# A change to a kernel

A Trainium2 kernel in raw Bass. Each change is traced through the code before it is run; then its result is given, and at the end why.

## The kernel

This version passes the check below. Lines that stand in the diff are not repeated here, as marked.

~~~python
import concourse.bass as bass
from concourse import mybir
from contextlib import ExitStack
def lora_prompt_pool_kernel(
    nc: bass.Bass,
    x: bass.AP,
    prompt_type: bass.AP,
    language: bass.AP,
    lora_A: bass.AP,
    lora_B: bass.AP,
    lang_embed: bass.AP,
    W1: bass.AP,
    b1: bass.AP,
    v: bass.AP,
    out: bass.AP,
# ... lines 16 to 21 stand in the diff
    B, S, D = x.shape
    L, R, _ = lora_A.shape
    A = W1.shape[1]
    P = 128
    NS = S // P
    ND = D // P
    NT = 3
# ... lines 29 to 38 stand in the diff
    with ctx:
        def sb(name, shape, dt=fp32):
            return ctx.enter_context(nc.sbuf_tensor(name, shape, dt))
# ... lines 42 to 75 stand in the diff
        type_i = sb("type_i", [B, 1], i32)
# ... lines 77 to 83 stand in the diff
        parts = sb("parts", [P, S], bf16)
        zc = sb("zc", [P, 2, NS])
        rz = sb("rz", [P, 2, NS])
        bank = [ctx.enter_context(nc.psum_tensor(f"bank{i}", [P, 512], fp32)) for i in range(8)]
        xT_ps = [bank[0], bank[1]]
        proj_ps = [bank[2], bank[3]]
        lora_ps = [bank[4], bank[5]]
        score_ps = bank[6]
# ... lines 92 to 123 stand in the diff
            with eng.Fori(1, STEPS - 1) as i:
                for u in range(U):
                    body(i, u)
            for u in range(U):
# ... lines 128 to 136 stand in the diff
            over(sp, load)
            def store(i, u):
                b = i * U + u
                sp.wait_ge(o_ready, b + 1)
                sp.dma_start(out_v[bass.ds(b, 1), :, :, :].rearrange("b p c d -> (b p) c d"), o[:, u, :, :]
                             ).then_inc(stored[u], 16)
            over(sp, store)
            for u in range(U):
# ... lines 145 to 235 stand in the diff
                        last = nc.tensor.transpose(xT_ps[u % 2][:, c * S + s * P:c * S + (s + 1) * P],
                                                   x_in[:, u, s, c * P:(c + 1) * P], ident[:])
                last.then_inc(transposed, 1)
            def project(i, u):
# ... lines 240 to 275 stand in the diff
                last = nc.tensor.transpose(work_ps[0:B, s * P:(s + 1) * P], s_col[:, s, :], ident[:])
            last.then_inc(s_row_done, 1)
            pe.wait_ge(max_ready, 1)
# ... lines 279 to 286 stand in the diff
                for s in range(NS):
                    last = nc.tensor.matmul(arg_ps[u % 2][:, s * S:(s + 1) * S],
                                            pick[:, bass.ds(b, 1), :].rearrange("p a n -> p (a n)"),
                                            parts[:], start=False, stop=(s == NS - 1))
# ... lines 291 to 361 stand in the diff
            def link(ins):
                chain[0] += 1
# ... lines 364 to 457 stand in the diff
    import numpy as _np
    import concourse.bacc as _bacc
    from concourse import mybir as _mybir
    from concourse.bass_utils import run_bass_kernel_spmd as _run
    nc = _bacc.Bacc("TRN2", target_bir_lowering=False, num_devices=1)
    arrays, args = {}, []
    for name in _INS:
        a = _np.ascontiguousarray(inputs[name])
        arrays[f"in_{name}"] = a
        args.append(nc.dram_tensor(f"in_{name}", a.shape, _mybir.dt.from_np(a.dtype), kind="ExternalInput").ap())
    out = nc.dram_tensor("out", inputs["x"].shape, _mybir.dt.float32, kind="ExternalOutput").ap()
    lora_prompt_pool_kernel(nc, *args, out)
    r = _run(nc, [arrays], core_ids=[0])
    return r.results[0]["out"]
~~~

## The check

Each version is built for the chip and then run in the instruction-level simulator with its race detector on. The run must end, and the outputs must be finite and agree with the reference within bounds. A version can fail by a data race, a semaphore race, a deadlock, NaN or inf, wrong values, a read of memory that it has not written, or a refusal by the build. The simulator fills memory that was never written with NaN and refuses most reads of bytes that still belong to an earlier tile.

## Change 1, to the kernel above

~~~diff
--- before.py
+++ after.py
@@ -16,6 +16,7 @@
 ):
     fp32 = mybir.dt.float32
     bf16 = mybir.dt.bfloat16
+    f32r = mybir.dt.float32r
     i32 = mybir.dt.int32
     ALU = mybir.AluOpType
     ACT = mybir.ActivationFunctionType
@@ -29,10 +30,19 @@
     U = 4
     STEPS = B // U
     T0 = A
-    M = A + R
-    DZ = D + 1
+    REP = 3
+    TL = T0 + (REP - 1) * R
+    M = T0 + REP * R
+    K = M + 2
+    DZ = D + 2
     NEG = -1e30
     LOWEST = -3e38
+    LOG2E = 1.4426950408889634
+    ROUND = 12582912.0
+    LN2_HI = 0.693359375
+    LN2_LO = -2.12194440e-4
+    LN2 = 0.6931471805599453
+    NUDGE = 6e-5
     x_v = x.rearrange("b (c p) d -> b p c d", p=P)
     out_v = out.rearrange("b (c p) d -> b p c d", p=P)
     ctx = ExitStack()
@@ -42,34 +52,45 @@
         def sem(name):
             return ctx.enter_context(nc.semaphore(name))
         x_in = sb("x_in", [P, U, NS, D])
-        x1 = sb("x1", [P, B, NS, DZ + 1])
+        x1 = sb("x1", [P, B, NS, DZ])
         xT = sb("xT", [P, 2, ND, S])
-        tanh = sb("tanh", [A, 2, S])
-        tT = sb("tT", [P, 2, S])
-        pT = sb("pT", [P, 2, NS, S])
+        tanh = sb("tanh", [A, U, S])
+        tT = sb("tT", [P, U, S], f32r)
+        q = sb("q", [P, U, NS, S], f32r)
+        y = sb("y", [P, U, NS, DZ])
+        yh = sb("yh", [P, U, NS, DZ], f32r)
+        yl = sb("yl", [P, U, NS, DZ], f32r)
         o = sb("o", [P, U, NS, D])
-        wall = sb("wall", [P, L, ND * M + D])
-        wsel = sb("wsel", [P, 2, ND * M + D])
+        wall = sb("wall", [P, L, ND, M])
+        wallB = sb("wallB", [P, L, D])
+        wsel = sb("wsel", [P, U, ND, M])
+        wselB = sb("wselB", [P, U, D], f32r)
         mask = sb("mask", [P, NT, NS, S], bf16)
         pick = sb("pick", [P, B, P], bf16)
+        picked = sb("picked", [P, B])
         ident = sb("ident", [P, P])
         identb = sb("identb", [P, P], bf16)
         ones = sb("ones", [P, P])
         lA = sb("lA", [R, L, D])
         lAn = sb("lAn", [L * R, D])
-        lB = sb("lB", [P, L, ND, R])
+        lB = sb("lB", [P, L * ND, R])
+        lBx = sb("lBx", [P, L * ND, P])
+        hB = sb("hB", [P, L * D], f32r)
+        rB = sb("rB", [P, L * D])
         w1 = sb("w1", [P, ND, A])
         G = sb("G", [R, L, A])
         b1r = sb("b1r", [1, A])
         v_sb = sb("v_sb", [A, 1])
         emb = sb("emb", [L, D])
-        embT = sb("embT", [P, ND, L])
+        embT = sb("embT", [P, L, ND])
         biasL = sb("biasL", [L, A])
         bias = sb("bias", [A, B])
         ids_i = sb("ids_i", [P, 2, B], i32)
         ids = sb("ids", [P, 2, B])
         lang_hot = sb("lang_hot", [L, B])
         part = sb("part", [P, 1])
+        low = sb("low", [P, 1])
+        sign = sb("sign", [P, 1])
         cnt_t = sb("cnt_t", [P, NT, NS])
         cnt = sb("cnt", [P, B, NS])
         hot = sb("hot", [P, NT, B])
@@ -77,7 +98,11 @@
         type_r = sb("type_r", [B, 1])
         hot_r = sb("hot_r", [B, NT])
         s_col = sb("s_col", [P, NS, B])
-        s_row = sb("s_row", [B, S])
+        n_col = sb("n_col", [P, NS, B])
+        f_col = sb("f_col", [P, NS, B])
+        g_col = sb("g_col", [P, NS, B])
+        q_bias = sb("q_bias", [P, NS, B])
+        n_row = sb("n_row", [B, S])
         pre = sb("pre", [B, S + 1])
         suf = sb("suf", [B, S + 1])
         m = sb("m", [B, 2, S])
@@ -92,32 +117,54 @@
         work_ps = bank[7]
         arg_ps = [bank[0], bank[1]]
         pool_ps = [[bank[2], bank[3]], [bank[4], bank[5]]]
-        loaded_w = sem("loaded_w")
+        core_loaded = sem("core_loaded")
+        more_loaded = sem("more_loaded")
+        ident_ready = sem("ident_ready")
         consts = sem("consts")
-        wall_zero = sem("wall_zero")
+        early_dve = sem("early_dve")
         link_d = sem("link_d")
-        setup_pe = sem("setup_pe")
-        setup_dve = sem("setup_dve")
+        small_T = sem("small_T")
+        G_ready = sem("G_ready")
+        folded = sem("folded")
+        lBx_ready = sem("lBx_ready")
+        B_T = sem("B_T")
+        wall_ready = sem("wall_ready")
+        hB_ready = sem("hB_ready")
+        wallB_ready = sem("wallB_ready")
+        bias_L = sem("bias_L")
+        bias_ready = sem("bias_ready")
         x_loaded = [sem(f"x_loaded{u}") for u in range(U)]
         transposed = sem("transposed")
         xT_ready = sem("xT_ready")
         w_selected = sem("w_selected")
         projected = sem("projected")
         tanh_ready = sem("tanh_ready")
+        th_ready = sem("th_ready")
         t_ready = sem("t_ready")
         lora_done = sem("lora_done")
         scored = sem("scored")
         x1_ready = sem("x1_ready")
         s_col_ready = sem("s_col_ready")
         s_row_done = sem("s_row_done")
+        f_ready = sem("f_ready")
+        g_ready = sem("g_ready")
         max_ready = sem("max_ready")
         arg_ready = sem("arg_ready")
-        p_ready = sem("p_ready")
+        q_ready = sem("q_ready")
+        y_ready = sem("y_ready")
+        yh_ready = sem("yh_ready")
+        yl_ready = sem("yl_ready")
         pooled = sem("pooled")
         o_ready = sem("o_ready")
         stored = [sem(f"stored{u}") for u in range(U)]
-        NW = 11
+        N_CORE, N_MORE = 6, 4
         block = ctx.enter_context(nc.Block())
+        def at(i, u, ahead):
+            return i + (u + ahead) // U, (u + ahead) % U
+        def exists(i, u, ahead):
+            return not isinstance(i, int) or 0 <= i * U + u + ahead < B
+        def reused(i, u, slots):
+            return not isinstance(i, int) or i * U + u >= slots
         def over(eng, body):
             for u in range(U):
                 body(0, u)
@@ -128,9 +175,14 @@
                 body(STEPS - 1, u)
         @block.sync
         def _(sp):
+            for dst, src in (
+                (lAn[:], lora_A.rearrange("l r d -> (l r) d")),
+                (w1[:], W1.rearrange("(c p) a -> p c a", p=P)),
+            ):
+                sp.dma_start(dst, src).then_inc(core_loaded, 16)
             def load(i, u):
                 b = i * U + u
-                if not (isinstance(i, int) and i == 0):
+                if reused(i, u, U):
                     sp.wait_ge(x1_ready, b - U + 1)
                 sp.dma_start(x_in[:, u, :, :], x_v[bass.ds(b, 1), :, :, :].rearrange("b p c d -> (b p) c d")
                              ).then_inc(x_loaded[u], 16)
@@ -145,91 +197,98 @@
                 sp.wait_ge(stored[u], 16 * STEPS)
         @block.gpsimd
         def _(pool):
-            chain = [0]
-            def did(ins):
-                chain[0] += 1
-                ins.then_inc(consts, 1)
-            did(nc.gpsimd.memset(ones[:], 1.0))
-            did(nc.gpsimd.memset(pick[:], 0.0))
-            did(nc.gpsimd.memset(mask[:], 0.0))
-            did(nc.gpsimd.memset(identb[:], 0.0))
-            pool.wait_ge(consts, chain[0])
-            did(nc.gpsimd.affine_select(out=ident[:], in_=ones[:], compare_op=ALU.is_equal, fill=0.0, base=0,
-                                        pattern=[[-1, P]], channel_multiplier=1))
-            did(nc.gpsimd.affine_select(out=identb[:], in_=ones[:], compare_op=ALU.is_equal, fill=0.0, base=0,
-                                        pattern=[[-1, P]], channel_multiplier=1))
+            nc.gpsimd.memset(ones[:], 1.0).then_inc(consts, 1)
+            pool.wait_ge(consts, 1)
+            for dst in (ident, identb):
+                nc.gpsimd.affine_select(out=dst[:], in_=ones[:], compare_op=ALU.is_equal, fill=0.0, base=0,
+                                        pattern=[[-1, P]], channel_multiplier=1).then_inc(ident_ready, 1)
+            nc.gpsimd.iota(part[:], pattern=[[0, 1]], base=0, channel_multiplier=1,
+                           allow_small_or_imprecise_dtypes=True)
+            nc.gpsimd.memset(low[:], 0.0)
+            nc.gpsimd.memset(mask[:], 0.0)
+            nc.gpsimd.memset(parts[:], 0.0).then_inc(consts, 1)
+            pool.wait_ge(consts, 2)
+            nc.gpsimd.affine_select(out=low[:], in_=low[:], compare_op=ALU.not_equal, fill=1.0, base=-(K - 1),
+                                    pattern=[[0, 1]], channel_multiplier=1).then_inc(consts, 1)
+            pool.wait_ge(consts, 3)
+            nc.gpsimd.affine_select(out=sign[:], in_=ones[:, 0:1], compare_op=ALU.is_ge, fill=0.0, base=-(T0 + R),
+                                    pattern=[[0, 1]], channel_multiplier=1).then_inc(consts, 1)
+            pool.wait_ge(consts, 4)
+            nc.gpsimd.affine_select(out=sign[:], in_=sign[:], compare_op=ALU.is_ge, fill=0.0, base=T0 + 2 * R - 1,
+                                    pattern=[[0, 1]], channel_multiplier=-1).then_inc(consts, 1)
+            pool.wait_ge(consts, 5)
+            nc.gpsimd.tensor_tensor(low[:], low[:], sign[:], ALU.add).then_inc(consts, 1)
+            pool.wait_ge(consts, 6)
+            nc.gpsimd.tensor_scalar(sign[:], low[:], -2.0, 1.0, ALU.mult, ALU.add).then_inc(consts, 1)
             for c in range(NS):
-                did(nc.gpsimd.affine_select(out=mask[:, 0, c, :], in_=mask[:, 0, c, :], compare_op=ALU.is_ge, fill=NEG,
-                                            base=-c * P, pattern=[[1, S]], channel_multiplier=-1))
-                did(nc.gpsimd.affine_select(out=mask[:, 1, c, :], in_=mask[:, 1, c, :], compare_op=ALU.is_ge, fill=NEG,
-                                            base=c * P, pattern=[[-1, S]], channel_multiplier=1))
-                did(nc.gpsimd.affine_select(out=mask[:, 2, c, :], in_=mask[:, 2, c, :], compare_op=ALU.not_equal,
-                                            fill=NEG, base=c * P, pattern=[[-1, S]], channel_multiplier=1))
-            first = nc.gpsimd.affine_select(out=pick[:], in_=pick[:], compare_op=ALU.not_equal, fill=-1.0, base=0,
-                                            pattern=[[-1, B], [0, P]], channel_multiplier=1)
-            did(first)
-            pool.wait_ge(consts, chain[0])
-            did(nc.gpsimd.affine_select(out=pick[:], in_=pick[:], compare_op=ALU.not_equal, fill=-1.0, base=-B,
-                                        pattern=[[-1, B], [0, P]], channel_multiplier=1))
-            did(nc.gpsimd.iota(part[:], pattern=[[0, 1]], base=0, channel_multiplier=1,
-                               allow_small_or_imprecise_dtypes=True))
+                for t, base, step in ((0, c * P + 1, 1), (1, S - c * P, -1), (2, S - 1, 0)):
+                    nc.gpsimd.iota(cnt_t[:, t, c:c + 1], pattern=[[0, 1]], base=base, channel_multiplier=step,
+                                   allow_small_or_imprecise_dtypes=True)
             for c in range(NS):
-                did(nc.gpsimd.iota(cnt_t[:, 0, c:c + 1], pattern=[[0, 1]], base=c * P + 1, channel_multiplier=1,
-                                   allow_small_or_imprecise_dtypes=True))
-                did(nc.gpsimd.iota(cnt_t[:, 1, c:c + 1], pattern=[[0, 1]], base=S - c * P, channel_multiplier=-1,
-                                   allow_small_or_imprecise_dtypes=True))
-                did(nc.gpsimd.iota(cnt_t[:, 2, c:c + 1], pattern=[[0, 1]], base=S - 1, channel_multiplier=0,
-                                   allow_small_or_imprecise_dtypes=True))
-            did(nc.gpsimd.memset(x1[:, :, :, D:DZ], 1.0))
-            did(nc.gpsimd.memset(parts[:], 0.0))
-            assert chain[0] == NCONST
-            pool.wait_ge(consts, NCONST)
+                for t, compare, base, step in ((0, ALU.is_ge, -c * P, 1), (1, ALU.is_ge, c * P, -1),
+                                               (2, ALU.not_equal, c * P, -1)):
+                    nc.gpsimd.affine_select(out=mask[:, t, c, :], in_=mask[:, t, c, :], compare_op=compare, fill=NEG,
+                                            base=base, pattern=[[step, S]], channel_multiplier=-step)
+            nc.gpsimd.memset(x1[:, :, :, D:DZ], 1.0).then_inc(consts, 1)
             def select(i, u):
                 b = i * U + u
                 lang = pool.value_load(ids_i[0:1, 0, bass.ds(b, 1)], min_val=0, max_val=L - 1)
-                if not (isinstance(i, int) and i == 0 and u < 2):
-                    pool.wait_ge(lora_done, b - 1)
-                nc.gpsimd.tensor_copy(wsel[:, u % 2, :], wall[:, bass.ds(lang, 1), :].rearrange("p a n -> p (a n)")
+                if reused(i, u, U):
+                    pool.wait_ge(lora_done, b - U + 1)
+                nc.gpsimd.tensor_copy(wsel[:, u, :, :], wall[:, bass.ds(lang, 1), :, :].rearrange("p a c n -> p (a c) n"))
+                if isinstance(i, int) and i == 0 and u == 0:
+                    pool.wait_ge(wallB_ready, 1)
+                nc.gpsimd.tensor_copy(wselB[T0:P, u, :], wallB[T0:P, bass.ds(lang, 1), :].rearrange("p a n -> p (a n)")
                                       ).then_inc(w_selected, 1)
-            pool.wait_ge(loaded_w, 16 * NW)
-            pool.wait_ge(setup_dve, SETUP_DVE)
+            pool.wait_ge(more_loaded, 16 * N_MORE)
+            pool.wait_ge(wall_ready, 1)
             over(pool, select)
+            def low_y(i, u):
+                b = i * U + u
+                pool.wait_ge(yh_ready, b + 1)
+                if reused(i, u, U):
+                    pool.wait_ge(pooled, b - U + 1)
+                nc.gpsimd.tensor_tensor(yl[:, u, :, :], y[:, u, :, :], yh[:, u, :, :].bitcast(fp32), ALU.subtract
+                                        ).then_inc(yl_ready, 1)
+            over(pool, low_y)
         @block.tensor
         def _(pe):
-            pe.wait_ge(loaded_w, 16 * NW)
-            pe.wait_ge(consts, NCONST)
             W = work_ps
+            pe.wait_ge(core_loaded, 16 * N_CORE)
+            pe.wait_ge(ident_ready, 2)
             for c in range(ND):
-                last = nc.tensor.transpose(W[:, 64 * c:64 * c + L * R], lAn[:, c * P:(c + 1) * P], ident[0:L * R, 0:L * R])
-            for c in range(ND):
-                last = nc.tensor.transpose(W[:, 128 + L * c:128 + L * (c + 1)], emb[:, c * P:(c + 1) * P], ident[0:L, 0:L])
+                nc.tensor.transpose(W[:, 64 * c:64 * c + L * R], lAn[:, c * P:(c + 1) * P], ident[0:L * R, 0:L * R])
+                nc.tensor.transpose(W[:, 128 + L * c:128 + L * (c + 1)], emb[:, c * P:(c + 1) * P], ident[0:L, 0:L])
             for l in range(L):
                 for c in range(ND):
-                    last = nc.tensor.matmul(W[0:R, 192 + A * l:192 + A * (l + 1)], lB[:, l, c, :], w1[:, c, :],
+                    last = nc.tensor.matmul(W[0:R, 192 + A * l:192 + A * (l + 1)], lB[:, l * ND + c, :], w1[:, c, :],
                                             start=(c == 0), stop=(c == ND - 1))
-            last.then_inc(setup_pe, 1)
-            for l in range(L):
-                for c in range(ND):
-                    last = nc.tensor.transpose(bank[l // 2][0:R, (l % 2) * D + c * P:(l % 2) * D + (c + 1) * P],
-                                               lB[:, l, c, :], ident[:])
-            last.then_inc(setup_pe, 1)
-            pe.wait_ge(setup_dve, 1)
+            last.then_inc(small_T, 1)
+            pe.wait_ge(G_ready, 1)
             for l in range(L):
                 for c in range(ND):
                     last = nc.tensor.matmul(bank[2][:, (l * ND + c) * A:(l * ND + c + 1) * A], lA[:, l, c * P:(c + 1) * P],
                                             G[:, l, :], start=True, stop=True)
-            last.then_inc(setup_pe, 1)
+            last.then_inc(folded, 1)
+            pe.wait_ge(lBx_ready, 1)
+            pe.wait_ge(more_loaded, 16 * N_MORE)
             for c in range(ND):
-                last = nc.tensor.matmul(bank[3][0:L, 0:A], embT[:, c, :], w1[:, c, :], start=(c == 0), stop=False)
-            last = nc.tensor.matmul(bank[3][0:L, 0:A], ones[0:1, 0:L], b1r[:], start=False, stop=True)
-            last.then_inc(setup_pe, 1)
-            pe.wait_ge(setup_dve, SETUP_DVE)
-            nc.tensor.matmul(bank[6][0:A, 0:B], biasL[:], lang_hot[:], start=True, stop=True).then_inc(setup_pe, 1)
-            pe.wait_ge(setup_dve, SETUP_DVE + 1)
+                nc.tensor.matmul(bank[3][0:L, 0:A], embT[:, :, c], w1[:, c, :], start=(c == 0), stop=False)
+            nc.tensor.matmul(bank[3][0:L, 0:A], ones[0:1, 0:L], b1r[:], start=False, stop=True).then_inc(bias_L, 1)
+            pe.wait_ge(lBx_ready, 1)
+            for l in range(L):
+                for c in range(ND):
+                    last = nc.tensor.transpose(bank[4 + l // 2][:, (l % 2) * D + c * P:(l % 2) * D + (c + 1) * P],
+                                               lBx[:, l * ND + c, :], ident[:])
+            last.then_inc(B_T, 1)
+            pe.wait_ge(bias_L, 2)
+            nc.tensor.matmul(bank[6][0:A, 0:B], biasL[:], lang_hot[:], start=True, stop=True).then_inc(bias_L, 1)
+            pe.wait_ge(wallB_ready, 1)
+            pe.wait_ge(bias_ready, 1)
             def transpose(i, u):
                 b = i * U + u
                 pe.wait_ge(x_loaded[u], 16 * (i + 1))
-                if not (isinstance(i, int) and i == 0 and u < 2):
+                if reused(i, u, 2):
                     pe.wait_ge(xT_ready, b - 1)
                 for c in range(ND):
                     for s in range(NS):
@@ -240,36 +299,36 @@
                 b = i * U + u
                 pe.wait_ge(xT_ready, b + 1)
                 pe.wait_ge(w_selected, b + 1)
-                if not (isinstance(i, int) and i == 0 and u < 2):
+                if reused(i, u, 2):
                     pe.wait_ge(tanh_ready, b - 1)
                     pe.wait_ge(t_ready, b - 1)
                 for c in range(ND):
-                    last = nc.tensor.matmul(proj_ps[u % 2][0:M, 0:S], wsel[:, u % 2, c * M:(c + 1) * M],
+                    last = nc.tensor.matmul(proj_ps[u % 2][0:M, 0:S], wsel[:, u, c, :],
                                             xT[:, u % 2, c, :], start=(c == 0), stop=(c == ND - 1))
                 last.then_inc(projected, 1)
             def finish(i, u):
                 b = i * U + u
                 pe.wait_ge(t_ready, b + 1)
-                if not (isinstance(i, int) and i == 0 and u < 2):
+                if reused(i, u, 2):
                     pe.wait_ge(x1_ready, b - 1)
                 for s in range(NS):
-                    last = nc.tensor.matmul(lora_ps[u % 2][:, s * D:(s + 1) * D], tT[T0:T0 + R + 1, u % 2, s * P:(s + 1) * P],
-                                            wsel[T0:T0 + R + 1, u % 2, ND * M:ND * M + D], start=True, stop=True)
+                    last = nc.tensor.matmul(lora_ps[u % 2][:, s * D:(s + 1) * D], tT[T0:K, u, s * P:(s + 1) * P],
+                                            wselB[T0:K, u, :], start=True, stop=True)
                 last.then_inc(lora_done, 1)
                 pe.wait_ge(tanh_ready, b + 1)
                 for s in range(NS):
-                    last = nc.tensor.matmul(score_ps[:, bass.ds(b * NS + s, 1)], tanh[:, u % 2, s * P:(s + 1) * P],
+                    last = nc.tensor.matmul(score_ps[:, bass.ds(b * NS + s, 1)], tanh[:, u, s * P:(s + 1) * P],
                                             v_sb[:], start=True, stop=True)
                 last.then_inc(scored, 1)
             transpose(0, 0)
             def step(i, u):
-                final = isinstance(i, int) and i == STEPS - 1 and u == U - 1
-                if not final:
-                    transpose(i + (u + 1) // U, (u + 1) % U)
+                if exists(i, u, 1):
+                    transpose(*at(i, u, 1))
                 project(i, u)
-                if not (isinstance(i, int) and i == 0 and u == 0):
-                    finish(i - (u == 0), (u - 1) % U)
+                if exists(i, u, -2):
+                    finish(*at(i, u, -2))
             over(pe, step)
+            finish(STEPS - 1, U - 2)
             finish(STEPS - 1, U - 1)
             pe.wait_ge(s_col_ready, 1)
             for s in range(NS):
@@ -279,8 +338,8 @@
             def argument(i, u):
                 b = i * U + u
                 kind = pe.value_load(ids_i[0:1, 1, bass.ds(b, 1)], min_val=0, max_val=NT - 1)
-                if not (isinstance(i, int) and i == 0 and u < 2):
-                    pe.wait_ge(p_ready, b - 1)
+                if reused(i, u, 2):
+                    pe.wait_ge(q_ready, b - 1)
                 nc.tensor.matmul(arg_ps[u % 2][:, :], identb[:],
                                  mask[:, bass.ds(kind, 1), :, :].rearrange("p a c n -> p (a c n)"),
                                  start=True, stop=False)
@@ -291,71 +350,89 @@
                 last.then_inc(arg_ready, 1)
             def pool_rows(i, u):
                 b = i * U + u
-                pe.wait_ge(p_ready, b + 1)
-                if not (isinstance(i, int) and i == 0 and u < 2):
+                pe.wait_ge(q_ready, b + 1)
+                pe.wait_ge(yl_ready, b + 1)
+                if reused(i, u, 2):
                     pe.wait_ge(o_ready, b - 1)
                 for j in range(NS):
                     for s in range(NS):
-                        last = nc.tensor.matmul(pool_ps[u % 2][j][:, 0:DZ], pT[:, u % 2, s, j * P:(j + 1) * P],
-                                                x1[:, bass.ds(b, 1), s, 0:DZ].rearrange("p a n -> p (a n)"),
-                                                start=(s == 0), stop=(s == NS - 1))
+                        for k, part_y in enumerate((yh, yl)):
+                            last = nc.tensor.matmul(pool_ps[u % 2][j][:, 0:DZ], q[:, u, s, j * P:(j + 1) * P],
+                                                    part_y[:, u, s, :], start=(s + k == 0), stop=(s + k == NS))
                 last.then_inc(pooled, 1)
             argument(0, 0)
             def row_step(i, u):
-                final = isinstance(i, int) and i == STEPS - 1 and u == U - 1
-                if not final:
-                    argument(i + (u + 1) // U, (u + 1) % U)
+                if exists(i, u, 1):
+                    argument(*at(i, u, 1))
                 pool_rows(i, u)
             over(pe, row_step)
         @block.scalar
         def _(act):
             for dst, src in (
+                (lB[:], lora_B.rearrange("l (c p) r -> p (l c) r", p=P)),
+                (lA[:], lora_A.rearrange("l r d -> r l d")),
+                (emb[:], lang_embed),
+                (v_sb[:], v.rearrange("(a o) -> a o", o=1)),
+            ):
+                act.dma_start(dst, src).then_inc(core_loaded, 16)
+            for dst, src in (
                 (ids_i[:, 0, :], language.rearrange("(a n) -> a n", a=1).to_broadcast([P, B])),
+                (b1r[:], b1.rearrange("(o a) -> o a", o=1)),
                 (ids_i[:, 1, :], prompt_type.rearrange("(a n) -> a n", a=1).to_broadcast([P, B])),
                 (type_i[:], prompt_type.rearrange("(n a) -> n a", a=1)),
-                (lAn[:], lora_A.rearrange("l r d -> (l r) d")),
-                (lA[:], lora_A.rearrange("l r d -> r l d")),
-                (lB[:].rearrange("p l c r -> p (l c) r"), lora_B.rearrange("l (c p) r -> p (l c) r", p=P)),
-                (w1[:], W1.rearrange("(c p) a -> p c a", p=P)),
-                (b1r[:], b1.rearrange("(o a) -> o a", o=1)),
-                (v_sb[:], v.rearrange("(a o) -> a o", o=1)),
-                (emb[:], lang_embed),
             ):
-                act.dma_start(dst, src).then_inc(loaded_w, 16)
-            act.wait_ge(wall_zero, 1)
-            act.dma_start(wall[T0 + R:T0 + R + 1, :, ND * M:ND * M + D],
-                          lang_embed.rearrange("(o l) d -> o l d", o=1)).then_inc(loaded_w, 16)
-            act.wait_ge(setup_dve, SETUP_DVE + 1)
+                act.dma_start(dst, src).then_inc(more_loaded, 16)
+            act.wait_ge(B_T, 1)
+            for n in range(L // 2):
+                last = nc.scalar.copy(hB[T0:P, n * 2 * D:(n + 1) * 2 * D], bank[4 + n][T0:P, :])
+            last.then_inc(hB_ready, 1)
+            act.wait_ge(bias_L, 3)
+            nc.scalar.copy(bias[:], bank[6][0:A, 0:B]).then_inc(bias_ready, 1)
+            act.wait_ge(bias_ready, 1)
             def copy_xT(i, u):
                 b = i * U + u
                 act.wait_ge(transposed, b + 1)
-                if not (isinstance(i, int) and i == 0 and u < 2):
+                if reused(i, u, 2):
                     act.wait_ge(projected, b - 1)
                 nc.scalar.copy(xT[:, u % 2, :, :].rearrange("p c n -> p (c n)"), xT_ps[u % 2][:]).then_inc(xT_ready, 1)
-            def do_tanh(i, u):
+            def narrow(i, u):
                 b = i * U + u
                 act.wait_ge(projected, b + 1)
-                if not (isinstance(i, int) and i == 0 and u < 2):
-                    act.wait_ge(scored, b - 1)
-                nc.scalar.activation(tanh[:, u % 2, :], proj_ps[u % 2][0:A, 0:S], ACT.Tanh,
+                if reused(i, u, U):
+                    act.wait_ge(scored, b - U + 1)
+                nc.scalar.copy(tT[T0:M, u, :], proj_ps[u % 2][T0:M, 0:S]).then_inc(th_ready, 1)
+                nc.scalar.activation(tanh[:, u, :], proj_ps[u % 2][0:A, 0:S], ACT.Tanh,
                                      bias=bias[:, bass.ds(b, 1)]).then_inc(tanh_ready, 1)
             copy_xT(0, 0)
             def step(i, u):
-                final = isinstance(i, int) and i == STEPS - 1 and u == U - 1
-                if not final:
-                    copy_xT(i + (u + 1) // U, (u + 1) % U)
-                do_tanh(i, u)
+                if exists(i, u, 1):
+                    copy_xT(*at(i, u, 1))
+                narrow(i, u)
             over(act, step)
-            def probs(i, u):
+            act.wait_ge(f_ready, 1)
+            nc.scalar.activation(g_col[:], f_col[:], ACT.Exp).then_inc(g_ready, 1)
+            def high_y(i, u):
+                b = i * U + u
+                act.wait_ge(y_ready, b + 1)
+                if reused(i, u, U):
+                    act.wait_ge(pooled, b - U + 1)
+                nc.scalar.copy(yh[:, u, :, :], y[:, u, :, :]).then_inc(yh_ready, 1)
+            def powers(i, u):
                 b = i * U + u
                 act.wait_ge(arg_ready, b + 1)
-                if not (isinstance(i, int) and i == 0 and u < 2):
-                    act.wait_ge(pooled, b - 1)
+                if reused(i, u, U):
+                    act.wait_ge(pooled, b - U + 1)
                 for s in range(NS):
-                    last = nc.scalar.activation(pT[:, u % 2, s, :], arg_ps[u % 2][:, s * S:(s + 1) * S], ACT.Exp,
-                                                bias=s_col[:, s, bass.ds(b, 1)])
-                last.then_inc(p_ready, 1)
-            over(act, probs)
+                    last = nc.scalar.activation(q[:, u, s, :], arg_ps[u % 2][:, s * S:(s + 1) * S], ACT.Exp,
+                                                bias=q_bias[:, s, bass.ds(b, 1)], scale=LN2)
+                last.then_inc(q_ready, 1)
+            high_y(0, 0)
+            high_y(0, 1)
+            def row_step(i, u):
+                powers(i, u)
+                if exists(i, u, 2):
+                    high_y(*at(i, u, 2))
+            over(act, row_step)
         @block.vector
         def _(dve):
             chain = [0]
@@ -364,94 +441,126 @@
                 ins.then_inc(link_d, 1)
                 dve.wait_ge(link_d, chain[0])
             W = work_ps
-            nc.vector.memset(wall[:, :, ND * M:ND * M + D], 0.0).then_inc(wall_zero, 1)
-            dve.wait_ge(loaded_w, 16 * NW)
-            dve.wait_ge(consts, NCONST)
-            link(nc.vector.memset(wsel[:], 0.0))
-            link(nc.vector.memset(tT[:], 1.0))
-            link(nc.vector.memset(pre[:, 0:1], LOWEST))
-            link(nc.vector.memset(suf[:, S:S + 1], LOWEST))
+            nc.vector.memset(tT[T0:P, :, :].bitcast(fp32), 1.0)
+            nc.vector.memset(pre[:, 0:1], LOWEST)
+            nc.vector.memset(suf[:, S:S + 1], LOWEST)
+            link(nc.vector.memset(lBx[:], 0.0))
+            dve.wait_ge(ident_ready, 2)
+            link(nc.vector.tensor_tensor(picked[:], ident[:, 0:B], ident[:, B:2 * B], ALU.add))
+            link(nc.vector.tensor_tensor(picked[:], picked[:], ident[:, 2 * B:3 * B], ALU.add))
+            nc.vector.tensor_scalar(pick[:], picked[:].rearrange("p (b a) -> p b a", a=1).to_broadcast([P, B, P]),
+                                    -1.0, None, ALU.mult).then_inc(early_dve, 1)
+            dve.wait_ge(small_T, 1)
+            nc.vector.tensor_copy(G[:].rearrange("r l a -> r (l a)"), W[0:R, 192:192 + L * A]).then_inc(G_ready, 1)
+            for k in range(REP):
+                nc.vector.tensor_copy(wall[:, :, :, A + k * R:A + (k + 1) * R],
+                                      W[:, 0:128].rearrange("p (c l r) -> p l c r", c=ND, l=L))
+            link(nc.vector.tensor_copy(embT[:], W[:, 128:128 + ND * L].rearrange("p (c l) -> p l c", c=ND)))
+            for k in range(REP):
+                nc.vector.tensor_copy(lBx[:, :, T0 + k * R:T0 + (k + 1) * R], lB[:])
+            nc.vector.tensor_copy(lBx[:, :, M:K], embT[:].rearrange("p l (c a) -> p (l c) a", a=1).to_broadcast([P, L * ND, 2])
+                                  ).then_inc(lBx_ready, 1)
+            dve.wait_ge(folded, 1)
+            for l in range(L):
+                last = nc.vector.tensor_tensor(wall[:, l, :, 0:A], bank[2][:, l * ND * A:(l + 1) * ND * A].rearrange("p (c a) -> p c a", c=ND),
+                                               w1[:], ALU.add)
+            last.then_inc(wall_ready, 1)
+            dve.wait_ge(more_loaded, 16 * N_MORE)
             link(nc.vector.tensor_copy(ids[:], ids_i[:]))
+            dve.wait_ge(bias_L, 1)
+            nc.vector.tensor_copy(biasL[:], bank[3][0:L, 0:A])
+            dve.wait_ge(consts, 8)
+            nc.vector.tensor_scalar(lang_hot[:], ids[0:L, 0, :], part[0:L, :], None, ALU.is_equal).then_inc(bias_L, 1)
+            dve.wait_ge(hB_ready, 1)
+            for n in range(L // 2):
+                part_n = slice(n * 2 * D, (n + 1) * 2 * D)
+                link(nc.vector.tensor_scalar(rB[T0:P, part_n], bank[4 + n][T0:P, :], low[T0:P, :], None, ALU.mult))
+            nc.vector.scalar_tensor_tensor(wallB[T0:P, :, :].rearrange("p l d -> p (l d)"), hB[T0:P, :].bitcast(fp32),
+                                           sign[T0:P, :], rB[T0:P, :], ALU.mult, ALU.add).then_inc(wallB_ready, 1)
+            def low_t(i, u):
+                b = i * U + u
+                dve.wait_ge(th_ready, b + 1)
+                nc.vector.tensor_tensor(tT[TL:M, u, :], proj_ps[u % 2][TL:M, 0:S], tT[TL:M, u, :].bitcast(fp32),
+                                        ALU.subtract).then_inc(t_ready, 1)
+            def add_lora(i, u):
+                b = i * U + u
+                dve.wait_ge(lora_done, b + 1)
+                nc.vector.tensor_tensor(x1[:, bass.ds(b, 1), :, 0:D].rearrange("p a c d -> p (a c) d"),
+                                        lora_ps[u % 2][:].rearrange("p (c d) -> p c d", c=NS),
+                                        x_in[:, u, :, :], ALU.add).then_inc(x1_ready, 1)
+            def step(i, u):
+                low_t(i, u)
+                if exists(i, u, -2):
+                    add_lora(*at(i, u, -2))
+            over(dve, step)
+            add_lora(STEPS - 1, U - 2)
+            add_lora(STEPS - 1, U - 1)
+            dve.wait_ge(scored, B)
+            nc.vector.tensor_copy(s_col[:], score_ps[:, 0:B * NS].rearrange("p (b s) -> p s b", s=NS)).then_inc(s_col_ready, 1)
+            dve.wait_ge(s_col_ready, 1)
+            link(nc.vector.tensor_scalar(n_col[:], s_col[:], LOG2E, ROUND, ALU.mult, ALU.add))
+            link(nc.vector.tensor_scalar(n_col[:], n_col[:], ROUND, None, ALU.subtract))
+            link(nc.vector.scalar_tensor_tensor(f_col[:], n_col[:], -LN2_HI, s_col[:], ALU.mult, ALU.add))
+            nc.vector.scalar_tensor_tensor(f_col[:], n_col[:], -LN2_LO, f_col[:], ALU.mult, ALU.add).then_inc(f_ready, 1)
+            nc.vector.tensor_scalar(q_bias[:], n_col[:], LN2, NUDGE, ALU.mult, ALU.add)
             link(nc.vector.tensor_copy(type_r[:], type_i[:]))
-            link(nc.vector.tensor_scalar(lang_hot[:], ids[0:L, 0, :], part[0:L, :], None, ALU.is_equal))
             for t in range(NT):
-                link(nc.vector.tensor_single_scalar(hot[:, t, :], ids[:, 1, :], float(t), op=ALU.is_equal))
+                nc.vector.tensor_single_scalar(hot[:, t, :], ids[:, 1, :], float(t), op=ALU.is_equal)
                 link(nc.vector.tensor_single_scalar(hot_r[:, t:t + 1], type_r[:], float(t), op=ALU.is_equal))
+            dve.wait_ge(s_row_done, 1)
+            link(nc.vector.tensor_scalar(n_row[:], work_ps[0:B, 0:S], LOG2E, ROUND, ALU.mult, ALU.add))
+            link(nc.vector.tensor_scalar(n_row[:], n_row[:], ROUND, None, ALU.subtract))
+            link(nc.vector.tensor_tensor_scan(pre[:, 1:S + 1], n_row[:], n_row[:], LOWEST, ALU.max, ALU.max))
+            link(nc.vector.tensor_tensor_scan(suf[:, S - 1::-1], n_row[:, ::-1], n_row[:, ::-1], LOWEST, ALU.max, ALU.max))
+            link(nc.vector.tensor_tensor(m[:, 0, :], pre[:, 0:S], suf[:, 1:S + 1], ALU.max))
+            link(nc.vector.tensor_scalar(m[:, 1, :], m[:, 0, :], hot_r[:, 2:3], None, ALU.mult))
+            link(nc.vector.scalar_tensor_tensor(m[:, 0, :], pre[:, 1:S + 1], hot_r[:, 0:1], m[:, 1, :], ALU.mult, ALU.add))
+            link(nc.vector.scalar_tensor_tensor(m[:, 1, :], suf[:, 0:S], hot_r[:, 1:2], m[:, 0, :], ALU.mult, ALU.add))
+            link(nc.vector.tensor_copy(parts[0:B, :], m[:, 1, :]))
+            link(nc.vector.tensor_tensor(m[:, 0, :], m[:, 1, :], parts[0:B, :], ALU.subtract))
+            link(nc.vector.tensor_copy(parts[B:2 * B, :], m[:, 0, :]))
+            link(nc.vector.tensor_copy(m[:, 1, :], parts[B:2 * B, :]))
+            nc.vector.tensor_tensor(parts[2 * B:3 * B, :], m[:, 0, :], m[:, 1, :], ALU.subtract).then_inc(max_ready, 1)
+            def weigh(i, u):
+                b = i * U + u
+                if reused(i, u, U):
+                    dve.wait_ge(yl_ready, b - U + 1)
+                for s in range(NS):
+                    last = nc.vector.tensor_scalar(y[:, u, s, :], x1[:, bass.ds(b, 1), s, :].rearrange("p a d -> p (a d)"),
+                                                   g_col[:, s, bass.ds(b, 1)], None, ALU.mult)
+                last.then_inc(y_ready, 1)
+            dve.wait_ge(g_ready, 1)
+            weigh(0, 0)
+            weigh(0, 1)
             for c in range(NS):
                 link(nc.vector.tensor_scalar(cnt[:, :, c], hot[:, 0, :], cnt_t[:, 0, c:c + 1], None, ALU.mult))
                 for t in range(1, NT):
                     link(nc.vector.scalar_tensor_tensor(cnt[:, :, c], hot[:, t, :], cnt_t[:, t, c:c + 1],
                                                         cnt[:, :, c], ALU.mult, ALU.add))
-            dve.wait_ge(setup_pe, 1)
-            for c in range(ND):
-                for l in range(L):
-                    nc.vector.tensor_copy(wall[:, l, c * M + A:(c + 1) * M], W[:, 64 * c + R * l:64 * c + R * (l + 1)])
-            nc.vector.tensor_copy(embT[:].rearrange("p c l -> p (c l)"), W[:, 128:128 + ND * L])
-            nc.vector.tensor_copy(G[:].rearrange("r l a -> r (l a)"), W[0:R, 192:192 + L * A]).then_inc(setup_dve, 1)
-            dve.wait_ge(setup_pe, 2)
-            for l in range(L):
-                nc.vector.tensor_copy(wall[T0:T0 + R, l, ND * M:ND * M + D], bank[l // 2][0:R, (l % 2) * D:(l % 2 + 1) * D])
-            dve.wait_ge(setup_pe, 3)
-            for l in range(L):
-                for c in range(ND):
-                    nc.vector.tensor_tensor(wall[:, l, c * M:c * M + A], bank[2][:, (l * ND + c) * A:(l * ND + c + 1) * A],
-                                            w1[:, c, :], ALU.add)
-            dve.wait_ge(setup_pe, 4)
-            nc.vector.tensor_copy(biasL[:], bank[3][0:L, 0:A]).then_inc(setup_dve, 1)
-            dve.wait_ge(setup_pe, 5)
-            nc.vector.tensor_copy(bias[:], bank[6][0:A, 0:B]).then_inc(setup_dve, 1)
-            def copy_t(i, u):
-                b = i * U + u
-                dve.wait_ge(projected, b + 1)
-                if not (isinstance(i, int) and i == 0 and u < 2):
-                    dve.wait_ge(lora_done, b - 1)
-                nc.vector.tensor_copy(tT[T0:T0 + R, u % 2, :], proj_ps[u % 2][T0:T0 + R, 0:S]).then_inc(t_ready, 1)
-            def add_lora(i, u):
-                b = i * U + u
-                dve.wait_ge(lora_done, b + 1)
-                nc.vector.tensor_tensor(x1[:, bass.ds(b, 1), :, 0:D].rearrange("p a c d -> p (a c) d"),
-                                        lora_ps[u % 2][:].rearrange("p (c d) -> p c d", c=NS),
-                                        x_in[:, u, :, :], ALU.add).then_inc(x1_ready, 1)
-            def step(i, u):
-                copy_t(i, u)
-                if not (isinstance(i, int) and i == 0 and u == 0):
-                    add_lora(i - (u == 0), (u - 1) % U)
-            over(dve, step)
-            add_lora(STEPS - 1, U - 1)
-            dve.wait_ge(scored, B)
-            nc.vector.tensor_copy(s_col[:], score_ps[:, 0:B * NS].rearrange("p (b s) -> p s b", s=NS)).then_inc(s_col_ready, 1)
-            dve.wait_ge(s_row_done, 1)
-            link(nc.vector.tensor_copy(s_row[:], work_ps[0:B, 0:S]))
-            link(nc.vector.tensor_tensor_scan(pre[:, 1:S + 1], s_row[:], s_row[:], LOWEST, ALU.max, ALU.max))
-            link(nc.vector.tensor_tensor_scan(suf[:, S - 1::-1], s_row[:, ::-1], s_row[:, ::-1], LOWEST, ALU.max, ALU.max))
-            link(nc.vector.tensor_tensor(m[:, 0, :], pre[:, 0:S], suf[:, 1:S + 1], ALU.max))
-            link(nc.vector.tensor_scalar(m[:, 1, :], m[:, 0, :], hot_r[:, 2:3], None, ALU.mult))
-            link(nc.vector.scalar_tensor_tensor(m[:, 0, :], pre[:, 1:S + 1], hot_r[:, 0:1], m[:, 1, :], ALU.mult, ALU.add))
-            link(nc.vector.scalar_tensor_tensor(m[:, 1, :], suf[:, 0:S], hot_r[:, 1:2], m[:, 0, :], ALU.mult, ALU.add))
-            link(nc.vector.tensor_copy(parts[0:B, :], m[:, 1, :]))
-            nc.vector.tensor_tensor(parts[B:2 * B, :], m[:, 1, :], parts[0:B, :], ALU.subtract).then_inc(max_ready, 1)
             chain0 = chain[0]
             def output(i, u):
                 b = i * U + u
-                q = u % 2
+                k = u % 2
                 n = b * 2 + chain0
                 dve.wait_ge(pooled, b + 1)
                 for j in range(NS):
-                    last = nc.vector.tensor_tensor(zc[:, q, j:j + 1], pool_ps[q][j][:, D:DZ], cnt[:, bass.ds(b, 1), j], ALU.mult)
+                    last = nc.vector.tensor_tensor(zc[:, k, j:j + 1], pool_ps[k][j][:, D:D + 1], cnt[:, bass.ds(b, 1), j], ALU.mult)
                 last.then_inc(link_d, 1)
                 dve.wait_ge(link_d, n + 1)
-                nc.vector.reciprocal(rz[:, q, :], zc[:, q, :]).then_inc(link_d, 1)
+                nc.vector.reciprocal(rz[:, k, :], zc[:, k, :]).then_inc(link_d, 1)
                 dve.wait_ge(link_d, n + 2)
-                if not (isinstance(i, int) and i == 0):
+                if reused(i, u, U):
                     dve.wait_ge(stored[u], 16 * i)
                 for j in range(NS):
-                    last = nc.vector.scalar_tensor_tensor(o[:, u, j, :], pool_ps[q][j][:, 0:D], rz[:, q, j:j + 1],
+                    last = nc.vector.scalar_tensor_tensor(o[:, u, j, :], pool_ps[k][j][:, 0:D], rz[:, k, j:j + 1],
                                                           x1[:, bass.ds(b, 1), j, 0:D].rearrange("p a d -> p (a d)"),
                                                           ALU.mult, ALU.add)
                 last.then_inc(o_ready, 1)
-            over(dve, output)
-NCONST = 4 + 2 + 6 + 2 + 1 + 6 + 2
-SETUP_DVE = 2
+            def row_step(i, u):
+                if exists(i, u, 2):
+                    weigh(*at(i, u, 2))
+                output(i, u)
+            over(dve, row_step)
 _INS = ['x', 'itok_B_0_2', 'itok_B_0_3', 'L0_cond_lora_A', 'L0_cond_lora_B', 'L0_cond_lang_embed',
         'L1_cond_W1', 'L1_cond_b1', 'L1_cond_v']
 def kernel(**inputs):
~~~

### Trace

1. The hunks, in order.
- Constants: `f32r`, `REP = 3`, `TL`, `M`, `K`, `DZ = D + 2`, exp-splitting constants.
- SBUF: `tanh`, `tT`, `wsel` go to U slots. New are `q`, `y`, `yh`, `yl`, `wallB`, `wselB`, `hB`, `rB`, `lBx`, `picked`, `low`, `sign`, `n_col`, `f_col`, `g_col`, `q_bias`, `n_row`.
- Semaphores: `loaded_w` splits into `core_loaded` and `more_loaded`; the setup semaphores split; helpers `at`, `exists`, `reused`.
- Sync: two core loads.
- GpSimd: `did` chain removed, fewer increments of `consts`; `select` copies twice; new `low_y`.
- PE: setup reordered over banks 7, 2, 3, 4/5, 6; `finish` lags two; `pool_rows` uses `yh`, `yl`.
- ScalarE: loads, `hB`, `bias`, `narrow`, `high_y`, `powers`.
- VectorE: setup rewritten, `low_t`, integer exponents, three-part `parts`, `weigh`.

2. Shapes. `xT_ps[u % 2][:]` holds ND·S = 512 and `arg_ps` holds NS·S = 512; the old `NCONST` (6 masks) gives NS = 2, so S = 256, D = 256. `64 * c` with `W[:, 0:128]` split as `(c l r)` gives L·R = 64. `bank[4 + l // 2]` with two banks suggests L = 4, R = 16. A = 64 gives 192 + 4·64 = 448 ≤ 512 and bank 2 use 8·64 = 512. Then T0 = 64, TL = 96, M = 112, K = 114; starts 64 and 96 sit on quadrants. A and B are not printed; `3 * B ≤ 128` suggests B = 32.

3. DMA counts. `core_loaded`: 2 on sync + 4 on ScalarE = 6 = `N_CORE`; the wait is for the full 96. `more_loaded`: 4 loads, waited at 64. Both match.

4. `consts` count. Increments: `ones` 1, `parts` 2, `low` 3, `sign` 4, `sign` 5, add 6, `tensor_scalar` 7, `x1` memset 8. `dve.wait_ge(consts, 8)` takes the full count, and waits 1 to 6 each follow their only possible increment.

5. GpSimd setup writes with no increment: `iota(part)`, `memset(low)`, `memset(mask)` sit before the `parts` increment; the `cnt_t` iotas and `mask` selects sit before the `x1` increment. The Trainium skill, GPSIMD Engine Reference, says a core starts the next instruction as soon as it finishes its share, and an instruction completes when all eight cores are done. All these cover 128 partitions, so the later increment follows them on each core. `wait_ge(consts, 2)` then separates `memset(low)` from its select. PE reads `mask` after `wallB_ready`, which VectorE raises after `consts ≥ 8`. Ordered.

6. `lBx`, `lB`. VectorE reads `lB` after `small_T`, which PE raises after `core_loaded`. `memset(lBx)` is linked; `embT` is linked before its broadcast read. Columns K..127 stay zero, so `hB[T0:P]` and `wallB[T0:P]` are fully written. PE reads `embT` after `lBx_ready`.

7. `bias_L` has increments from two engines: PE 1, VectorE (after `wait_ge(bias_L, 1)`) 2, PE (after `wait_ge(bias_L, 2)`) 3. Each is gated by the previous one, so no wait has two ways to be met.

8. Banks 4/5 in setup: ScalarE copies after `B_T`, VectorE reads after `hB_ready`, PE overwrites after `wallB_ready`. Bank 2: VectorE's reads precede `wall_ready`, and `project` waits `w_selected`, which follows it. Serial use throughout.

9. `tT` memset against ScalarE's write. `memset(tT[T0:P])` precedes the linked `lBx` memset; ScalarE passes `B_T`, which follows `lBx_ready`. Rows 112, 113 keep 1.0. For slot reuse `narrow` waits `scored ≥ b - U + 1`; in `finish` the score matmuls follow the lora matmuls that read `tT`, and matmuls complete in program order. The slot is free.

10. The bank `proj_ps[u % 2]` after `project(b)`. Three readers:
- ScalarE `copy(tT[T0:M, u, :], proj_ps[u % 2][T0:M, 0:S]).then_inc(th_ready, 1)`, partitions 64..111;
- ScalarE `activation(tanh..., proj_ps[u % 2][0:A, 0:S])`, partitions 0..63, issued straight after;
- VectorE `low_t`: `dve.wait_ge(th_ready, b + 1)`, then reads `proj_ps[u % 2][TL:M, 0:S]`, partitions 96..111.
For b = 0: `th_ready` = 1 releases `low_t` while the tanh runs on bank 2. Nothing orders the two; `tanh_ready` is not waited on by VectorE. Is it a collision? The Trainium skill, PSUM — Partial Sum Buffer, states that two engines collide on one bank × quadrant, reads included, and that different quadrants of a bank run clean. With A = 64 the tanh holds quadrants 0, 1 and `low_t` quadrant 3. The copy, which does touch quadrant 3, is complete by `th_ready`. For any A the tanh covers 0..A-1 and `low_t` starts above A, disjoint in quadrant when A is a multiple of 32. No collision. PE's rewrite at b = 2 waits `tanh_ready ≥ 1` and `t_ready ≥ 1`.

11. Deadlock in phase one. PE order: T0, T1, P0, T2, P1, T3, P2, F0, ... P(b) needs `w_selected ≥ b+1`; `select(4)` needs `lora_done ≥ 1` from F0, issued after P2, before P4. T(b+1) needs load b+1, which needs `x1_ready ≥ b-2`, i.e. `add_lora(b-3)`, needing F(b-3), issued in step b-1, and `low_t(b-1)`. F(b) waits `x1_ready ≥ b-1`: `add_lora(b-2)` follows `low_t(b)`, available. Tail calls cover B-2 and B-1. In the loop `at(i, 0, -2)` gives (i-1, 2). No cycle.

12. Exponent block. `f_col` final increments `f_ready`; `q_bias` has no increment, but the linked `type_r` copy follows, and ScalarE reads it after `arg_ready`, behind `max_ready`. `n_col` reads follow links. `parts` rows B.., 2B.. start at 32 and 64; each `tensor_tensor` has both SBUF inputs at partition 0. `pick` reaches PE through later VectorE increments.

13. Phase two. ScalarE: H0, H1, Q0, H2, Q1, ... H(b) waits `pooled ≥ b-3`; PE order A0, A1, R0, A2, R1; A(b) waits `q_ready ≥ b-1`. R(b) needs `yl_ready ≥ b+1`, from `low_y(b)`, after H(b), after `weigh(b)`. `weigh(b+2)` at step b waits `yl_ready ≥ b-1`, which also covers H(b-2)'s read of `y`. H(b) overwrites `yh` after pool_rows(b-4), itself after `low_y(b-4)`. `stop=(s + k == NS)` hits only (1, 1); DZ = 258 ≤ 512. `chain0` is taken after the `cnt` links, so `n = 2b + chain0` holds.

14. Arithmetic. Rows 64..79: th·hB; 80..95: th·(B − hB) through `low` = 1, `sign` = −1; 96..111: tl·hB; 112: h(emb); 113: remainder (`K - 1`). The sum reproduces t·B + emb. Weights: 2^(n − max n)·exp(f); the bias n·ln2 plus ln2·(−max) is consistent, and `NUDGE` cancels in the normalisation up to f32r rounding of a power of two. ScalarE exp error can leave `q` slightly off a power of two; the size against the tolerance cannot be formed.

15. Operand legality. f32r is a 4-byte type written by ScalarE, VectorE and GpSimd, and both matmul operands are f32r. `tT` rows 112, 113 are written through an fp32 bitcast with 1.0. On whether the builder accepts such producers the Trainium skill does not say. `o`, `x1` (B·2·258·4 = 66,048 bytes at B = 32) plus about 70 KiB of other tiles stay well under the limit.

16. Weighing. No certain fault was found. The riskiest new access is `low_t` reading `proj_ps` beside the tanh; `dve.wait_ge(th_ready, b + 1)` and the disjoint quadrants close it. Remaining risks, in order: a build refusal over f32r, a race report on uncounted GpSimd or VectorE writes or on the shared bank, then precision. The version is expected to pass.

Verdict before the run: it passes the check (chance of passing: 57 in 100).

### Result

The version failed with a data race.

~~~text
RaceCondition: Serialization hazard (Pool instruction with Q7 core 4 reading SBUF partitions 64-79 then Pool instruction with Q7 core 0 reading SBUF partitions 64-79): the earlier instruction is Pool instruction #31 and engine Pool is only synchronized with Pool instructions through #30 when the current instruction issues; two Q7 cores both reading, or both writing, the same 16 SBUF partitions at the same time can corrupt data and hang the Pool engine (seen on trn2 hardware). Make the Pool engine wait for the earlier instruction's completion before it issues the current one.
Earlier instruction:
I-230 :  PL TensorCopy out=[dt.float32@wsel_set:[[896, 128], [1, 224]]] in=[dt.float32@wall_set:R[Pool_tmp_235][[896, 128], [1, 224]]] 
Current instruction:
I-238 :  PL TensorCopy out=[dt.float32r@wselB_set+65536:[[1024, 64], [1, 256]]] in=[dt.float32@wallB_set:R[Pool_tmp_245][[1024, 64], [1, 256]]]  update:S[w_selected]++1
~~~

## Trying a fix

The message pairs two copies of `select`. The earlier, instruction #31 (I-230), fills `wsel` over 128 partitions, so core 4 serves 64-79. The current one, I-238, fills `wselB[T0:P, u, :]` over 64 partitions; its offset 65536 over a row of 1024 gives start 64. Cores are counted from there, so core 0 serves 64-79. Nothing waits for #31; Pool is synchronized only through #30. The change's second copy, with its `T0:P` slice, set this off. The next `select` has the reverse pair, and no wait on the earlier copy is guaranteed there either. A repair must either wait at both places or give both copies one core mapping. Copying all partitions does the latter for every pair, but `wallB` rows below `T0` are never written, so they need a memset.

~~~diff
--- before.py
+++ after.py
@@ -239,5 +239,5 @@
                 if isinstance(i, int) and i == 0 and u == 0:
                     pool.wait_ge(wallB_ready, 1)
-                nc.gpsimd.tensor_copy(wselB[T0:P, u, :], wallB[T0:P, bass.ds(lang, 1), :].rearrange("p a n -> p (a n)")
+                nc.gpsimd.tensor_copy(wselB[:, u, :], wallB[:, bass.ds(lang, 1), :].rearrange("p a n -> p (a n)")
                                       ).then_inc(w_selected, 1)
             pool.wait_ge(more_loaded, 16 * N_MORE)
@@ -442,4 +442,5 @@
                 dve.wait_ge(link_d, chain[0])
             W = work_ps
+            nc.vector.memset(wallB[0:T0, :, :], 0.0)
             nc.vector.memset(tT[T0:P, :, :].bitcast(fp32), 1.0)
             nc.vector.memset(pre[:, 0:1], LOWEST)
~~~

Every printed Pool compute instruction now starts at partition 0, so each core keeps its own 16 partitions in both directions. The new memset precedes the linked `lBx` memset and `wallB_ready`, which Pool awaits before reading `wallB`. No count or space total changes, and the matmul still reads only rows `T0:K`. The main risk is a second fault hidden behind this early stop, such as a later race or the precision of the split products. Chance of passing: 77 in 100.

The patched version passed the check.

The pass confirms that one core mapping for both `select` copies clears the reported race; it says nothing of the values on a chip, where the patched version was not run. The patch cures the fault without a new wait and keeps the change. It gives up the narrow copy: 64 partitions that no matmul reads are cleared and copied too. Neither hunk was tested alone. The two repairs named before the patch are not the only ones: moving one of the copies to another engine would also take the pair off the Pool engine.

## Why change 1 failed

The deciding rule comes from the message: two Q7 cores must not both read, or both write, the same 16 partitions without a completion wait, even on different tensors. The Trainium skill, GPSIMD Engine Reference, agrees that consecutive Pool instructions are no barrier between cores. Before the change, one full copy into `wsel[:, u % 2, :]` carried both weights, so the core mapping stayed the same from copy to copy. On trn2 the clash has been seen to corrupt data and hang the engine, as the message says; whether two cores meet depends on timing.

The trace in hindsight. No step examined the two copies in `select` as neighbours. Step 1 recorded "`select` copies twice"; steps 8 and 11 used `w_selected` only for cross-engine order and deadlock.

Step 5 came near the right test with "All these cover 128 partitions, so the later increment follows them on each core", but it looked only at the `consts` block and did not compare start partitions. Among the printed Pool compute instructions, the copy into `wselB[T0:P, u, :]` alone does not start at partition 0, and step 2 had already set T0 = 64.

Step 16's "The version is expected to pass" and its choice of `low_t` as the riskiest new access were therefore wrong; the patched version keeps `low_t` unchanged. The deciding shapes of step 2 hold.

Step 15's "about 70 KiB of other tiles" is too low: at the shapes of step 2, `x_in`, `q`, `y`, `yh`, `yl`, `o`, `pick` and the nine 4,096-byte tiles `xT`, `tanh`, `tT`, `wallB`, `wselB`, `lBx`, `hB`, `rB` and `lA` alone take 94,400 bytes per partition. The memory still suffices, so this slip did not cause the failure. Step 14's "The sum reproduces t·B + emb" leaves out the product tl·(B − hB), which no row carries; the patched version's values were within bounds all the same.

To carry over. When a change adds, moves or re-slices a GpSimd compute instruction, compare its start partition and range with those of the Pool instructions before and after it. If the start partitions differ, so that two different cores both read, or both write, the same 16 SBUF partitions, look for a wait on the earlier one's completion, even when both only read and the tensors differ.
